# A change to a kernel

A Trainium2 kernel in raw Bass. Each change is traced through the code before it is run; then its result is given, and at the end why.

## The inputs

From the reference program:

~~~python
kernel_name = 'mk_xattn_seq_d1_seqx_r2_027cd3'
~~~

The reference program's inputs, by name, type and shape:

~~~text
x: float32 [8, 224, 512]
ctx_1024: float32 [8, 750, 512]
mask_BxS_bf0: bool [8, 224]
L0_xattn_sa_wqkv: float32 [512, 1536]
L0_xattn_sa_wproj: float32 [512, 512]
L0_xattn_sa_bproj: float32 [512]
L0_xattn_ed_wkv: float32 [512, 1024]
L0_xattn_ed_wq: float32 [512, 512]
L0_xattn_ed_wproj: float32 [512, 512]
L0_xattn_ed_bproj: float32 [512]
L0_xattn_ff_w1: float32 [512, 2048]
L0_xattn_ff_b1: float32 [2048]
L0_xattn_ff_w2: float32 [2048, 512]
L0_xattn_ff_b2: float32 [512]
L0_xattn_ln1_g: float32 [512]
L0_xattn_ln1_b: float32 [512]
L0_xattn_ln2_g: float32 [512]
L0_xattn_ln2_b: float32 [512]
L0_xattn_ln3_g: float32 [512]
L0_xattn_ln3_b: float32 [512]
~~~

## The kernel

This version passes the check below. Parts that the changes do not touch are left out, as marked.

~~~python
from contextlib import ExitStack
import concourse.bass as bass
from concourse import mybir
ALU = mybir.AluOpType
ACT = mybir.ActivationFunctionType
AX_X = mybir.AxisListType.X
F32 = mybir.dt.float32
F32R = mybir.dt.float32r
U8 = mybir.dt.uint8
P = 128
LN_EPS = 1e-5
CTX_TILES = 6
MASKED = -1e30
HI, LO = 0, 1
PASSES = ((HI, HI), (HI, LO), (LO, HI))
class Count:
    def __init__(self, sem, unit=1, primed=0):
        self.sem, self.unit, self.primed = sem, unit, primed
# ... lines 19 to 26 left out
    def load(self, sp, first=0, last=None):
        depth = len(self.stage)
        for n, (src, _) in list(enumerate(self.units))[first:last]:
# ... lines 30 to 32 left out
    def round_hi(self, act, n):
        depth = len(self.stage)
        act.wait_ge(self.landed[n % depth], 16 * (n // depth + 1))
        act.copy(self.units[n][1][:, HI], self.view(self.stage[n % depth])).then_inc(self.hi_done, 1)
    def keep_lo(self, dve, n):
        dve.wait_ge(self.hi_done, n + 1)
        dve.tensor_tensor(self.units[n][1][:, LO], self.view(self.stage[n % len(self.stage)]),
                          self.units[n][1][:, HI].bitcast(F32), ALU.subtract).then_inc(self.lo_done, 1)
# ... lines 41 to 48 left out
        self.part, self.tiles, self.neg_half = part, tiles, neg_half
# ... lines 50 to 57 left out
        self.xhat_done = sem(f"{name}_xhat_done")
    def statistics(self, dve, t, src):
        dve.bn_stats(self.stats[:, t, :], src).then_inc(self.stats_done, 1)
# ... lines 61 to 68 left out
    def inverse_root(self, pool, r):
        pool.wait_ge(self.eps_done, r + 1)
        pool.tensor_tensor(self.rstd[:], self.var_eps[:], self.neg_half[0:self.part, 0:self.tiles],
                           ALU.pow).then_inc(self.rstd_done, 1)
    def normalise(self, dve, r, t, src, dst):
        if t == 0:
            dve.wait_ge(self.rstd_done, r + 1)
        dve.tensor_scalar(dst, src, self.mean_var[:, t, 0:1], self.rstd[:, t:t + 1],
                          ALU.subtract, ALU.mult).then_inc(self.xhat_done, 1)
# ... lines 78 to 81 left out
def product(pe, acc, lhs, rhs):
    steps = [(k, a, b) for k in range(4) for a, b in PASSES]
    for n, (k, a, b) in enumerate(steps):
        mm = pe.matmul(acc, lhs(a, k), rhs(b, k), start=n == 0, stop=n == len(steps) - 1)
    return mm
def feed_forward(nc, top, cn, x, ff_w1, ff_b1, ff_w2, ff_b2, ed_bproj, ln_params, ffn_out):
    B, T, C = x.shape
    FF = ff_w1.shape[1]
    KT, HT, CH = C // P, FF // P, FF // C
# ... lines 91 to 95 left out
        def sem(name):
            return top.enter_context(nc.semaphore("ff_" + name))
        def sb(name, shape, dt):
            return ph.enter_context(nc.sbuf_tensor("ff_" + name, shape, dt))
# ... lines 100 to 107 left out
        xT = sb("xT", [P, 2, KT, TOK], F32R)
# ... lines 109 to 111 left out
        bias = sb("bias", [P, 2, C], F32)
# ... lines 113 to 118 left out
        ln = LayerNorm("ff_ln", lambda n: top.enter_context(nc.semaphore(n)), sb, P, 2, cn["neg_half"])
# ... lines 120 to 133 left out
        ws = WeightSplitter(units, stage, [sem(f"w_landed{i}") for i in range(3)], sem("w_hi"), sem("w_lo"))
# ... lines 135 to 221 left out
                def normalise(g):
                    dve.wait_ge(x_landed, 16 * g + 16)
                    for t in range(2):
                        ln.statistics(dve, t, xin[:, t])
                    ln.variance(dve, g)
                    for t in range(2):
                        ln.normalise(dve, g, t, xin[:, t], xhat[:, t])
# ... lines 229 to 324 left out
def xattn_kernel(nc, x, ctx_in, mask, wqkv, wproj, bproj, ed_wkv, ed_wq, ed_wproj, ed_bproj,
                 ff_w1, ff_b1, ff_w2, ff_b2, ln1_g, ln1_b, ln2_g, ln2_b, ln3_g, ln3_b, out):
    B, T, C = x.shape
    FF = ff_w1.shape[1]
    KT = C // P
# ... lines 330 to 333 left out
    with ExitStack() as top:
        cn = {
            "ident": top.enter_context(nc.sbuf_tensor("ident", [P, P], F32)),
            "columns": top.enter_context(nc.sbuf_tensor("columns", [P, 6 * KT + FF // P], F32)),
            "one": top.enter_context(nc.sbuf_tensor("one", [P, 1], F32)),
            "neg_half": top.enter_context(nc.sbuf_tensor("neg_half", [P, 8], F32)),
            "ident_ready": top.enter_context(nc.semaphore("ident_ready")),
# ... lines 341 to 356 left out
    fill = {0: ("V", 1), 1: ("R", 0), 2: ("R", 1), 3: ("T", 0), 4: ("T", 1), 5: ("Y", 0), 6: ("Q", 0), 7: ("Q", 1),
            8: ("Y", 1),
            9: ("Q", 2), 10: ("Q", 3), 11: ("Y", 2), 12: ("K", 0), 13: ("K", 1), 14: ("Y", 3), 15: ("K", 2),
            17: ("K", 3)}
    items, late = [], []
# ... lines 362 to 369 left out
        late = []
# ... lines 371 to 381 left out
    for item in plan:
# ... lines 383 to 387 left out
        if item[0] in "TQKVPRYE":
# ... lines 389 to 394 left out
        self.items, self.uses = {}, {}
# ... lines 396 to 418 left out
    def sem(self, n):
        return self.sems[n % 2]
# ... lines 421 to 424 left out
def self_attention(nc, top, cn, w_first, ctx_tokens, ctx_landed, ctx_in, x, mask, wqkv, wproj, bproj, ed_wq, ed_wkv, ffn_out, qk_rows, res_out,
                   q2_out):
    B, T, C = x.shape
    KT = C // P
    H, HD, GH = 16, 32, 4
    TQ = T // 2
# ... lines 431 to 434 left out
    with ExitStack() as ph:
        def sem(name):
            return top.enter_context(nc.semaphore("sa_" + name))
        def sb(name, shape, dt):
            return ph.enter_context(nc.sbuf_tensor("sa_" + name, shape, dt))
        def pb(name, shape):
            return ph.enter_context(nc.psum_tensor("sa_" + name, shape, F32))
# ... lines 442 to 447 left out
        res = sb("res", [TQ, 2, C], F32)
        fin = sb("fin", [TQ, 2, C], F32)
        bias = sb("bias", [TQ, C], F32)
        xT = sb("xT", [P, 2, KT, T], F32R)
# ... lines 452 to 460 left out
        maxes = sb("maxes", [TQ, 4, 2], F32)
# ... lines 462 to 466 left out
        oT = sb("oT", [P, 2, KT, T], F32R)
# ... lines 468 to 472 left out
        ps_s = [pb(f"ps_s{i}", [P, 512]) for i in range(2)]
        ps_t = [pb(f"ps_t{i}", [P, 512]) for i in range(2)]
        ps_o = [pb(f"ps_o{i}", [P, 512]) for i in range(2)]
        ps_acc = [pb(f"ps_acc{i}", [P, 512]) for i in range(2)]
# ... lines 477 to 485 left out
        s_psum, max_done, inv_done, recip_done = (sem(n) for n in ("s_psum", "max_done", "inv_done", "recip_done"))
# ... lines 487 to 491 left out
        acc_psum = sem("acc_psum")
        acc_read = Count(sem("acc_read"), primed=2)
# ... lines 494 to 502 left out
        ws = WeightSplitter(units, stage + [rhat_t], [sem(f"w_landed{i}") for i in range(3)], sem("w_hi"),
# ... lines 504 to 520 left out
        with nc.Block() as block:
# ... lines 522 to 624 left out
            def _(act):
                act.sem_inc(acc_read.sem, 2)
                act.sem_inc(exp_done.sem, 2)
                def step(kind, b, items):
# ... lines 629 to 632 left out
                    for name, ids, acc, f, _, _ in items:
# ... lines 634 to 637 left out
                        if name == "exp":
                            act.wait_ge(max_done, 16 * b + (m + 1))
                            for q in range(2):
                                ins = act.activation(prob[:, m % 4, TQ * q:TQ + T * q],
                                                     prob[:, m % 4, TQ * q:TQ + T * q], ACT.Exp,
                                                     bias=maxes[:, m % 4, q:q + 1], scale=-1.0,
# ... lines 644 to 657 left out
                        if name in ("T", "R"):
                            gain = (0 if name == "T" else 2) * KT + 2 * m
                            for k in range(2):
                                ins = act.activation(f_tile(name, f)[:, k], a[:, T * k:T * (k + 1)], ACT.Identity,
                                                     bias=cn["columns"][:, gain + KT + k:gain + KT + k + 1],
                                                     scale=cn["columns"][:, gain + k:gain + k + 1])
# ... lines 664 to 668 left out
                            ins = act.copy(f_tile(name, f) if name == "P" else v[:, m], a[0:TQ, :])
# ... lines 670 to 672 left out
            def _(dve):
# ... lines 674 to 697 left out
                def step(kind, b, items):
# ... lines 699 to 709 left out
                    for name, ids, acc, f, _, s in items:
# ... lines 711 to 771 left out
                        if name == "P":
# ... lines 773 to 777 left out
                            ln2.statistics(dve, m, res[:, m])
# ... lines 779 to 782 left out
            def _(pe):
                def step(kind, b, items):
                    acc0, f0, _, _ = bases(kind, b)
                    use = {(i[0], *i[1]): i[3] for i in items}
                    for name, ids, acc, f, _, _ in items:
                        m = ids[0]
                        if name == "score":
                            if m % 8 == 0:
                                pe.wait_ge(stacked[m // 8], STACKED * b + STACKED)
                            if b > 0 or m >= 2:
                                pe.wait_ge(max_done, 16 * b + (m - 1))
                            for q in range(2):
                                mm = pe.matmul(ps_s[m % 2][0:TQ, T * q:T * q + TQ * (q + 1)],
                                               q_stack[:, m, TQ * q:TQ * (q + 1)], k_stack[:, m, 0:TQ * (q + 1)],
                                               start=True, stop=True)
                            mm.then_inc(s_psum, 1)
                        if name == "probT":
                            pe.wait_ge(exp_done.sem, exp_done.done(16 * b + m))
                            pe.wait_ge(probT_done.sem, probT_done.free(16 * b + m))
                            t, id_q = ps_t[m % 2], cn["ident"][0:TQ, 0:TQ]
                            for n in range(3):
                                mm = pe.transpose(t[0:TQ, TQ * n:TQ * (n + 1)], prob[:, m % 4, TQ * n:TQ * (n + 1)], id_q)
                            mm.then_inc(t_psum, 1)
                        if name == "value":
                            o = ps_o[m % 2]
                            pe.wait_ge(of_done.sem, of_done.free(KT * b + m))
                            pe.wait_ge(recip_done, KT * b + (m + 1))
                            for q in range(2):
                                pe.transpose(o[:, T + TQ * q:T + TQ * (q + 1)], rinv[:, m % 2, q, :],
                                             cn["ident"][0:TQ, 0:TQ])
                            if m == 0:
                                v1 = next(i[2] for i in items if i[:2] == ("V", (1,)))
                                pe.wait_ge(acc_read.sem, acc_read.done(acc0 + v1))
                            pe.wait_ge(probT_done.sem, probT_done.done(16 * b + (GH * m + GH - 1)))
                            for kt, cols in ((0, slice(0, T)), (1, slice(TQ, T))):
                                for j in range(GH):
                                    h = GH * m + j
                                    src = probT[0:TQ, h % 8, 0:T] if kt == 0 else probT[0:TQ, h % 8, T:T + TQ]
                                    mm = pe.matmul(o[HD * j:HD * (j + 1), cols], v[:, kt, HD * h:HD * (h + 1)], src,
                                                   start=kt == 0, stop=kt == 1)
                            mm.then_inc(o_psum, 1)
                        if name not in ("T", "Q", "K", "V", "P", "R", "Y"):
                            continue
                        a = ps_acc[acc % 2]
                        pe.wait_ge(acc_read.sem, acc_read.free(acc0 + acc))
                        if name in ("T", "R"):
                            src = xhat if name == "T" else rhat
                            if m == 0 and name == "T":
                                pe.wait_ge(ln1.xhat_done, 2 * b + 4)
                            if m == 0 and name == "R":
                                pe.wait_ge(ln2.xhat_done, 2 * b)
                            for k in range(2):
                                for t in range(2):
                                    mm = pe.transpose(a[:, T * k + TQ * t:T * k + TQ * (t + 1)],
                                                      src[:, t, P * (2 * m + k):P * (2 * m + k + 1)],
                                                      cn["ident"][0:TQ, 0:TQ])
                        elif name in ("Q", "K", "Y"):
                            src, wt = (rT, w["y"]) if name == "Y" else (xT, w[name.lower()])
                            if m == 0 and name != "K":
                                f_free.wait_done(pe, f0, use["R" if name == "Y" else "T", 1])
                            if kind == "first" and (name, m) == ("Q", 0):
                                pe.wait_ge(ws.lo_done, 2)
                            if kind == "first" and (name, m) == ("K", 0):
                                pe.wait_ge(ws.lo_done, 4)
                            if kind == "body" and (name, m) == ("Y", 0):
                                pe.wait_ge(ws.lo_done, 10)
                            mm = product(pe, a[:, 0:T], lambda c, k: wt[:, c, k, P * m:P * (m + 1)],
                                         lambda c, k: src[:, c, k, :])
                        else:
                            src, wt = (xT, w["v"]) if name == "V" else (oT, w["p"])
                            if (kind, name, m) in (("first", "V", 0), ("body0", "P", 0)):
                                pe.wait_ge(ws.lo_done, 6 if name == "V" else 8)
                            if name == "P" and m == 0:
                                pe.wait_ge(olo_done.sem, olo_done.done(KT * b + KT - 1))
                            mm = product(pe, a[0:TQ, :], lambda c, k: src[:, c, k, TQ * m:TQ * (m + 1)],
                                         lambda c, k: wt[:, c, k, :])
# ... lines 859 to 868 stand in the diff
            for part, i in enumerate(slots):
                if there:
# ... lines 871 to 936 stand in the diff
    KT = C // P
    HD, GH = 32, 4
    H = C // HD
    TQ = T // 2
    NT = CTX_TILES
    JT = J // NT
    JH = J // 2
    JP = JH + 1
    STACK_Q, STACK_K = (HI, LO, HI), (HI, HI, LO)
    KS = 3 * HD
    KM = KS + 2
    STACKED_K, STACKED_Q, STACKED_M = 16 * 3, 16 * 3, 16 * 2
    UNITS, SCORES, PAIRS, SUMS, XT = 12, 16, 3, 5, 8
    with ExitStack() as ph:
        def sem(name):
            return top.enter_context(nc.semaphore("ca_" + name))
        def sb(name, shape, dt):
            return ph.enter_context(nc.sbuf_tensor("ca_" + name, shape, dt))
        def pb(name):
            return ph.enter_context(nc.psum_tensor("ca_" + name, [P, 512], F32))
        wk = w_first
        wv = sb("wv", [P, 2, KT, C], F32R)
        wp = sb("wp", [P, KT, C], F32)
        xs = ctx_tile[0:JT]
        xT = sb("xT", [P, 2, KT, 2, JP], F32R)
        f32 = sb("f32", [P, 2, JH], F32)
        keys = sb("keys", [P, 2, 2, JP], F32R)
        k_stack = sb("k_stack", [KM, H, 2, JP], F32R)
# ... lines 965 to 976 stand in the diff
        ps_o = pb("ps_o")
        ps_acc = [pb(f"ps_acc{i}") for i in range(2)]
        shift = sb("shift", [JT, NT], F32)
        ln = LayerNorm("ca_ln", lambda n: top.enter_context(nc.semaphore(n)), sb, JT, NT, cn["neg_half"])
        res_landed, wp_landed, out_stored = sem("res_landed"), sem("wp_landed"), sem("out_stored")
# ... lines 982 to 988 stand in the diff
        acc_read = [sem(f"acc_read{i}") for i in range(2)]
        khi_done, mhi_done, xhi_done, xlo_done, shift_done = (
            sem(n) for n in ("khi_done", "mhi_done", "xhi_done", "xlo_done", "shift_done"))
        stage_t = probT[:].rearrange("p r h a t -> p (r h a t)")
        stage = [stage_t[:, 2 * C * i:2 * C * (i + 1)].rearrange("p (k n) -> p k n", k=2) for i in range(2)]
# ... lines 994 to 1006 stand in the diff
            @block.sync
            def _(sp):
                tokens = lambda a, b: a[b].rearrange("(t p) c -> p t c", p=TQ)
                ws.load(sp)
                sp.dma_start(wp[:], ed_wproj.rearrange("(k p) n -> p k n", p=P)).then_inc(wp_landed, 16)
                for item in plan:
                    name = item[0]
                    if name == "queries":
                        G = item[1]
                        b, g = G // KT, G % KT
                        if b > 0:
                            sp.wait_ge(p_psum, UNITS * (G - KT + 1))
# ... lines 1019 to 1025 stand in the diff
                            wait_acc_read(sp, place["K", G, a])
                        if G >= KT:
                            sp.wait_ge(p_psum, UNITS * (G - KT + 1))
                        for c, half in enumerate(STACK_K):
                            sp.dma_start(k_stack[HD * c:HD * (c + 1), GH * g:GH * (g + 1)].bitcast(F32),
                                         keys[:, half].bitcast(F32)).then_inc(k_stacked[g], 16)
# ... lines 1032 to 1038 stand in the diff
                    if name == "context":
                        b = item[1]
                        wait_acc_psum(sp, place["T", b - 1, KT - 1, 0])
                        wait_acc_psum(sp, place["T", b - 1, KT - 1, 1])
                        sp.dma_start(xs[:], ctx_in[b].rearrange("(p t) c -> p t c", t=NT)).then_inc(ctx_landed, 16)
                    if name == "result":
# ... lines 1045 to 1047 left out
                        sp.dma_start(res[:], tokens(res_out, b)).then_inc(res_landed, 16)
                    if name == "store":
                        b = item[1]
                        for m in range(2):
                            wait_acc_read(sp, place["E", b, m])
                        sp.dma_start(tokens(out, b), res[:]).then_inc(out_stored, 16)
                sp.wait_ge(out_stored, 16 * B)
# ... lines 1055 to 1101 stand in the diff
                        act.wait_ge(p_psum, UNITS * G + u + 1)
                        if u % GH == 0 and step >= PAIRS:
                            act.wait_ge(value_done, step - PAIRS + 1)
                            act.wait_ge(partial_done, sums_of(G - 1, u // GH))
                        act.activation(probT[0:JT, step % PAIRS, u % GH].rearrange("p a t -> p (a t)"),
# ... lines 1107 to 1125 stand in the diff
                            act.wait_ge(k_stacked[(G - 1) % KT], STACKED_K * ((G - 1) // KT + 1))
# ... lines 1127 to 1143 stand in the diff
                    if tiles[0] == 0:
                        dve.wait_ge(ctx_landed, 16 * b + 16)
                    for t in tiles:
                        ln.statistics(dve, t, xs[:, t])
                    if tiles[-1] == NT - 1:
                        ln.variance(dve, b)
                def offset(b):
                    dve.wait_ge(ln.rstd_done, b + 1)
# ... lines 1152 to 1217 stand in the diff
                def half_product(part, acc, lhs, rhs):
                    for k in (2 * part, 2 * part + 1):
# ... lines 1220 to 1231 stand in the diff
                            pe.wait_ge(exp_done, n - 1)
                        for i in range(2):
                            t = 2 * pair + i
                            mm = pe.matmul(ps_p[n % 2][0:JT, T * i:T * (i + 1)],
                                           k_stack[:, h, t // 3, JT * (t % 3):JT * (t % 3 + 1)], q_stack[:, h, :],
                                           start=True, stop=True)
# ... lines 1238 to 1250 stand in the diff
                        _, G, pair = item
                        b, step = G // KT, PAIRS * G + pair
                        pe.wait_ge(exp_done, GH * (step + 1))
# ... lines 1254 to 1260 stand in the diff
                                h = GH * (G % KT) + j
# ... lines 1262 to 1273 stand in the diff
                        if (g, a, part) == (0, 0, 0):
                            pe.wait_ge(xlo_done, XT * (b + 1))
                        mm = half_product(part, acc[:, 0:JP], lambda c, k: wk[:, c, k, P * g:P * (g + 1)],
                                          lambda c, k: xT[:, c, k, a, :])
                    if name == "V":
                        _, b, t, part = item
                        if (b, t, part) == (0, 0, 0):
                            pe.wait_ge(ws.lo_done, 2)
                        mm = half_product(part, acc[0:JT, :],
                                          lambda c, k: xT[:, c, k, t // 3, JT * (t % 3):JT * (t % 3 + 1)],
                                          lambda c, k: wv[:, c, k, :])
                    if name == "T":
                        _, b, m, a = item
                        if (m, a) == (0, 0):
                            pe.wait_ge(ln.xhat_done, NT * (b + 1))
                        for t in range(3):
                            mm = pe.transpose(acc[:, JT * t:JT * (t + 1)], xs[:, 3 * a + t, P * m:P * (m + 1)],
                                              ident[0:JT, 0:JT])
                    if name == "E":
                        _, b, m, part = item
# ... lines 1294 to 1316 stand in the diff
    "ln1_g", "ln1_b", "ln2_g", "ln2_b", "ln3_g", "ln3_b")]
def kernel(**inputs):
    import numpy as _np
    import concourse.bacc as _bacc
# ... lines 1321 to 1324 left out
    for name in _INS:
        a = _np.ascontiguousarray(inputs[name])
        arrays[f"in_{name}_dram"] = a
        args.append(nc.dram_tensor(f"in_{name}_dram", a.shape, _mybir.dt.from_np(a.dtype), kind="ExternalInput").ap())
# ... lines 1329 to 1332 left out
~~~

## The check

Each version is built for the chip and then run in the instruction-level simulator with its race detector on. The run must end, and the outputs must be finite and agree with the reference within bounds. A version can fail by a data race, a semaphore race, a deadlock, NaN or inf, wrong values, a read of memory that it has not written, or a refusal by the build. The simulator fills memory that was never written with NaN and refuses most reads of bytes that still belong to an earlier tile. The race detector takes semaphore waits and drains, with what follows from them, as order. Queue order serves between TensorE's matmuls and transposes, except in the row-tile case below; on another engine it does not order a compute instruction's write after an earlier compute instruction's read, whatever the distance. It also counts as data races, when nothing orders them, two engines on one PSUM bank and 32-partition quadrant, reads included; two matmuls from different row tiles of one tiling mode into one bank and quadrant; and two Pool instructions in which different Q7 cores both read or both write the same 16 partitions, the cores being counted from each operand's start partition. A wait on an engine's compute instruction covers its earlier compute instructions. Most reads of SBUF or PSUM bytes last written under another tensor's name are refused, padding included.

## Change 1, to the kernel above

~~~diff
--- before.py
+++ after.py
@@ -859,10 +859,12 @@
                         mm.then_inc(acc_psum, 1)
                 plans.run(pe, step)
 SLOTS = 12
+NORMALISE = (1, 3, 5, 7, 9, 10)
+STATISTICS = ((0, 5), (0, 7), (0, 9), (0, 11), (1, 0), (1, 1))
 def plan_cross_attention(B):
     NG = 4 * B
-    items = []
-    for s in range(-1, NG + 5):
+    items, late = [], []
+    for s in range(-1, NG + 6):
         g, b = s % 4, s // 4
         fill = {i: [] for i in range(SLOTS)}
         def put(slots, item, there):
@@ -871,66 +873,77 @@
                     fill[i].append(item + (part,))
         keys, now = 0 <= s < NG, 0 <= b < B
         if g == 0:
-            put((0, 1), ("E", b - 2, 0), 0 <= b - 2 < B)
-            put((2, 3), ("E", b - 2, 1), 0 <= b - 2 < B)
-            put((4, 6), ("K", s, 0), keys)
-            put((7, 8), ("K", s, 1), keys)
-            put((10, 11), ("V", b, 0), now)
-        elif g < 3:
+            put((0, 0, 1, 1), ("E", b - 2, 0), 0 <= b - 2 < B)
+            put((2, 3), ("K", s, 0), keys)
+            put((4, 5), ("K", s, 1), keys)
+            put((7, 9), ("V", b, 0), now)
+        elif g == 1:
             put((0, 1), ("K", s, 0), keys)
             put((2, 3), ("K", s, 1), keys)
-            put((4, 6), ("V", b, 2 * g - 1), now)
-            put((8, 10), ("V", b, 2 * g), now)
+            put((4, 5), ("V", b, 1), now)
+            put((6, 6, 7, 7), ("E", b - 2, 1), 0 <= b - 2 < B)
+            put((8, 9), ("V", b, 2), now)
+        elif g == 2:
+            put((0, 1), ("K", s, 0), keys)
+            put((2, 3), ("K", s, 1), keys)
+            put((5, 6), ("V", b, 3), now)
+            put((8, 9), ("V", b, 4), now)
         else:
-            put((0, 1), ("V", b, 5), now)
-            put((2, 3), ("K", s, 0), keys)
-            put((4, 5), ("K", s, 1), keys)
-            for n, i in enumerate((6, 7, 7, 8, 9, 10, 11, 11)):
+            put((0, 1), ("K", s, 0), keys)
+            put((2, 3), ("K", s, 1), keys)
+            put((4, 5), ("V", b, 5), now)
+            for n in range(8):
                 if b + 1 < B:
-                    fill[i].append(("T", b + 1, n // 2, n % 2))
+                    fill[4 + n].append(("T", b + 1, n % 4, n // 4))
         for i in range(SLOTS):
+            scores = []
+            if 0 <= s - 1 < NG and 4 <= i:
+                scores = [("score", s - 1, 2 * (i - 4) + a) for a in range(2)]
             if 0 <= s - 3 < NG:
                 items.append(("prob", s - 3, i))
+            if i == 2 and 0 <= s - 2 < NG:
+                items.append(("M", s - 2))
+            items += scores[:1]
+            items += fill[i]
+            items += late
+            late = [("T_rest",) + item[1:4] for item in fill[i] if item[0] == "T"]
+            items += [(item[0] + "_rest",) + item[1:3] for item in fill[i] if item[0] + str(item[3]) in ("K1", "E3")]
             if i == 3 and 0 <= s - 4 < NG:
-                items.append(("value", s - 4, 2))
-            items += fill[i]
-            if i == 4 and 0 <= s - 4 < NG:
-                items.append(("gather", s - 4))
+                items += [("value", s - 4, 2), ("D", s - 4)]
+            items += scores[1:]
+            if i == SLOTS - 1 and 0 <= s - 1 < NG:
+                items.append(("negate", s - 1))
             if i == 3 and keys:
                 items.append(("queries", s))
-            if i == 5 and 0 <= s - 2 < NG:
-                items.append(("M", s - 2))
-            if 0 <= s - 1 < NG and 3 <= i <= 10:
-                items += [("score", s - 1, 2 * (i - 3) + a) for a in range(2)]
-                if i == 10:
-                    items.append(("negate", s - 1))
-            if i in (7, 11) and 0 <= s - 3 < NG:
-                items.append(("value", s - 3, (i - 7) // 4))
-            if i == 11 and 0 <= s - 4 < NG:
-                items.append(("D", s - 4))
-            items += [("K_lo",) + item[1:3] for item in fill[i] if item[0] == "K" and item[3] == 1]
+            if i in (7, 10) and 0 <= s - 3 < NG:
+                items.append(("value", s - 3, (i - 7) // 3))
             if now and b + 1 < B:
-                if g == 1 and i < 3:
-                    items.append(("statistics", b + 1, i))
-                if g == 2 and i == 0:
+                if (g, i) in STATISTICS:
+                    items.append(("statistics", b + 1, STATISTICS.index((g, i))))
+                if g == 1 and i == 9:
                     items.append(("offset", b + 1))
-                if g == 2 and i in (0, 2, 4, 7, 8, 9):
-                    items.append(("normalise", b + 1, (0, 2, 4, 7, 8, 9).index(i)))
+                if g == 2 and i in NORMALISE:
+                    items.append(("normalise", b + 1, NORMALISE.index(i)))
         if g == 3 and b + 2 < B:
             items.append(("context", b + 2))
-        if g == 0 and 0 <= b - 2 < B:
+        if g == 1 and 0 <= b - 2 < B:
             items.append(("store", b - 2))
-        if g == 1 and 0 <= b - 1 < B:
+        if g == 2 and 0 <= b - 1 < B:
             items.append(("result", b - 1))
     return items
-def acc_numbers(plan):
-    place = {}
+def bank_numbers(plan):
+    acc, scores, used, taken = {}, {}, [0, 0], [-1, -1]
+    product = lambda item: item[:4] if item[0] == "T" else item[:3]
+    ends = {product(item): n for n, item in enumerate(plan) if item[0] in "KVET"}
     for item in plan:
-        if item[0] in ("K", "V", "E"):
-            place.setdefault(item[:-1], len(place))
-        elif item[0] in ("T", "M", "D"):
-            place[item] = len(place)
-    return place
+        if item[0] in "KVET" and product(item) not in acc:
+            bank = taken.index(min(taken))
+            acc[product(item)] = bank, used[bank]
+            used[bank] += 1
+            taken[bank] = ends[product(item)]
+        elif item[0] in ("score", "M"):
+            scores[item] = len(scores)
+    return acc, scores
 def cross_attention(nc, top, cn, w_first, ctx_tile, ctx_landed, ctx_in, ed_wkv, ed_wproj, res_out, q2_out, out):
     B, T, C = out.shape
     J = ctx_in.shape[1]
@@ -965,12 +978,12 @@
         q_stack = sb("q_stack", [KM, H, T], F32R)
         v = sb("v", [JT, 2, NT, C], F32)
         probT = sb("probT", [P, PAIRS, GH, 2, T], F32)
-        partial = sb("partial", [JT, 2, GH, T], F32)
+        partial = sb("partial", [JT, GH, T], F32)
         ones = sb("ones", [JT, HD], F32)
         maxes = sb("maxes", [TQ, 2, GH, 2], F32)
         negmax = sb("negmax", [TQ, 2, GH], F32)
         mrow = sb("mrow", [GH, 2, T], F32R)
-        oT = sb("oT", [P, KT, T], F32)
+        oT = sb("oT", [P, 2, KT, T], F32)
         res = sb("res", [TQ, 2, C], F32)
         ps_p = [pb(f"ps_p{i}") for i in range(2)]
         ps_s = [pb(f"ps_s{i}") for i in range(3)]
@@ -982,7 +995,7 @@
         k_stacked = [sem(f"k_stacked{g}") for g in range(KT)]
         q_stacked = [sem(f"q_stacked{g}") for g in range(KT)]
         m_stacked, constants_ready = sem("m_stacked"), sem("constants_ready")
-        s_psum, max_done, neg_done = sem("s_psum"), sem("max_done"), sem("neg_done")
+        s_psum, s_read, neg_done, d_psum = sem("s_psum"), sem("s_read"), sem("neg_done"), sem("d_psum")
         p_psum, exp_done, value_done = sem("p_psum"), sem("exp_done"), sem("value_done")
         partial_done, o_read, inv_done = sem("partial_done"), sem("o_read"), sem("inv_done")
         acc_psum = [sem(f"acc_psum{i}") for i in range(2)]
@@ -994,13 +1007,13 @@
         ws = WeightSplitter(weight_halves(ed_wkv[:, C:2 * C], wv), stage, [sem(f"w_landed{i}") for i in range(2)],
                             sem("w_hi"), sem("w_lo"))
         plan = plan_cross_attention(B)
-        place = acc_numbers(plan)
+        place, s_place = bank_numbers(plan)
         def acc_of(item):
-            return place[item[:-1] if item[0] in ("K", "V", "E") else item]
-        def wait_acc_psum(eng, n):
-            eng.wait_ge(acc_psum[n % 2], n // 2 + 1)
-        def wait_acc_read(eng, n):
-            eng.wait_ge(acc_read[n % 2], n // 2 + 1)
+            return place[item[:4] if item[0] == "T" else item[:3]]
+        def wait_acc_psum(eng, where):
+            eng.wait_ge(acc_psum[where[0]], where[1] + 1)
+        def wait_acc_read(eng, where):
+            eng.wait_ge(acc_read[where[0]], where[1] + 1)
         def sums_of(G, pair):
             return SUMS * G + 2 * pair + 1
         with nc.Block() as block:
@@ -1019,7 +1032,7 @@
                         for c, half in enumerate(STACK_Q):
                             sp.dma_start(q_stack[HD * c:HD * (c + 1), GH * g:GH * (g + 1), :].bitcast(F32),
                                          q2_out[b, half, g].rearrange("(j d) t -> d j t", d=HD)).then_inc(q_stacked[g], 16)
-                    if name == "K_lo" and item[2] == 1:
+                    if name == "K_rest" and item[2] == 1:
                         G = item[1]
                         g = G % KT
                         for a in range(2):
@@ -1032,7 +1045,7 @@
                     if name == "M":
                         G = item[1]
                         g = G % KT
-                        wait_acc_read(sp, acc_of(item))
+                        sp.wait_ge(s_read, s_place[item] + 1)
                         for half in (HI, LO):
                             sp.dma_start(q_stack[KS + half:KS + half + 1, GH * g:GH * (g + 1), :].bitcast(F32),
                                          mrow[:, half].bitcast(F32)).then_inc(m_stacked, 16)
@@ -1055,47 +1068,42 @@
             @block.gpsimd
             def _(pool):
                 pool.memset(xT[:, :, :, :, JH:JP].bitcast(F32), 0.0).then_inc(constants_ready, 1)
+                ln.inverse_root(pool, 0)
+                pool.wait_ge(ln.xhat_done, NT)
                 pool.wait_ge(constants_ready, 1)
+                pool.memset(ones[:], 1.0).then_inc(constants_ready, 1)
+                pool.wait_ge(constants_ready, 2)
                 pool.memset(k_stack[KS:KM].bitcast(F32), 1.0).then_inc(constants_ready, 1)
-                pool.wait_ge(constants_ready, 2)
-                pool.memset(ones[:], 1.0).then_inc(constants_ready, 1)
-                ln.inverse_root(pool, 0)
+                pool.wait_ge(constants_ready, 3)
                 for item in plan:
                     name = item[0]
-                    if name == "T":
-                        _, b, m, a = item
-                        n = XT * b + 2 * m + a
-                        wait_acc_read(pool, place[item])
-                        pool.tensor_tensor(xT[:, LO, m, a, 0:JH], f32[:, n % 2], xT[:, HI, m, a, 0:JH].bitcast(F32),
-                                           ALU.subtract).then_inc(xlo_done, 1)
                     if name == "prob" and item[2] % GH == GH - 1:
                         _, G, u = item
-                        pair, total = u // GH, partial[:, G % 2]
+                        pair, total = u // GH, partial[:]
                         half = lambda a: probT[0:JT, (PAIRS * G + pair) % PAIRS, :, a]
                         pool.wait_ge(exp_done, UNITS * G + u + 1)
                         if pair == 0:
-                            if G >= 2:
-                                wait_acc_psum(pool, place["D", G - 2])
+                            if G >= 1:
+                                pool.wait_ge(d_psum, G)
                             pool.tensor_tensor(total, half(0), half(1), ALU.add).then_inc(partial_done, 1)
                         else:
                             for a in range(2):
                                 pool.wait_ge(partial_done, sums_of(G, pair - 1) + a)
                                 pool.tensor_tensor(total, total, half(a), ALU.add).then_inc(partial_done, 1)
-                    if name == "statistics" and item[2] == 2:
+                    if name == "statistics" and item[2] == NT - 1:
                         ln.inverse_root(pool, item[1])
             @block.scalar
             def _(act):
                 def normalise(b, t):
                     if t == 0:
-                        act.wait_ge(shift_done, b + 1)
+                        act.wait_ge(shift_done, b)
                     act.activation(xs[:, t], xs[:, t], ACT.Identity, bias=shift[:, t:t + 1], scale=ln.rstd[:, t:t + 1])\
                         .then_inc(ln.xhat_done, 1)
-                for t in range(NT):
-                    normalise(0, t)
-                for u in range(2):
-                    ws.round_hi(act, u)
                 for item in plan:
                     name = item[0]
+                    if item == ("K", 0, 0, 0):
+                        for u in range(2):
+                            ws.round_hi(act, u)
                     if name == "prob":
                         _, G, u = item
                         step = PAIRS * G + u // GH
@@ -1107,19 +1115,19 @@
                                        ps_p[u % 2][0:JT, 0:2 * T], ACT.Exp).then_inc(exp_done, 1)
                     if name == "normalise":
                         normalise(item[1], item[2])
-                    if name == "gather":
-                        G = item[1]
-                        act.wait_ge(value_done, PAIRS * (G + 1))
-                        if G >= KT and G % KT == 0:
-                            wait_acc_psum(act, place["E", G // KT - 1, 1])
-                        act.copy(oT[:, G % KT], ps_o[:, 0:T]).then_inc(o_read, 1)
-                    if name not in ("K", "V", "T", "M"):
+                    if name == "M":
+                        G, n = item[1], s_place[item]
+                        act.wait_ge(s_psum, n + 1)
+                        if G > 0:
+                            act.wait_ge(m_stacked, STACKED_M * G)
+                        act.copy(mrow[:, HI], ps_s[n % 3][0:GH, 0:T]).then_inc(mhi_done, 1)
+                    if name not in ("K", "V", "T"):
                         continue
                     if name in ("K", "V") and item[-1] == 0:
                         continue
-                    n = acc_of(item)
-                    acc = ps_acc[n % 2]
-                    wait_acc_psum(act, n)
+                    bank, n = acc_of(item)
+                    acc = ps_acc[bank]
+                    wait_acc_psum(act, (bank, n))
                     if name == "K":
                         _, G, a, _ = item
                         if a == 0 and G > 0:
@@ -1127,17 +1135,18 @@
                         act.copy(keys[:, HI, a], acc[:, 0:JP]).then_inc(khi_done, 1)
                     if name == "V":
                         _, b, t, _ = item
-                        act.copy(v[:, b % 2, t], acc[0:JT, :]).then_inc(acc_read[n % 2], 1)
+                        act.copy(v[:, b % 2, t], acc[0:JT, :]).then_inc(acc_read[bank], 1)
                     if name == "T":
                         _, b, m, a = item
                         act.activation(xT[:, HI, m, a, 0:JH], acc[:, 0:JH], ACT.Identity,
                                        bias=cn["columns"][:, 3 * KT + m:3 * KT + m + 1],
                                        scale=cn["columns"][:, 2 * KT + m:2 * KT + m + 1]).then_inc(xhi_done, 1)
-                    if name == "M":
-                        G = item[1]
-                        if G > 0:
-                            act.wait_ge(m_stacked, STACKED_M * G)
-                        act.copy(mrow[:, HI], acc[0:GH, 0:T]).then_inc(mhi_done, 1)
+                        t = XT * b + 4 * a + m
+                        if t >= 2:
+                            act.wait_ge(xlo_done, t - 1)
+                        act.activation(f32[:, t % 2], acc[:, 0:JH], ACT.Identity,
+                                       bias=cn["columns"][:, 3 * KT + m:3 * KT + m + 1],
+                                       scale=cn["columns"][:, 2 * KT + m:2 * KT + m + 1]).then_inc(acc_read[bank], 1)
             @block.vector
             def _(dve):
                 def statistics(b, tiles):
@@ -1152,66 +1161,63 @@
                     dve.scalar_tensor_tensor(shift[:], ln.mean_var[:, :, 0], -1.0, ln.rstd[:], ALU.mult, ALU.mult)\
                         .then_inc(shift_done, 1)
                 statistics(0, range(NT))
-                offset(0)
-                for u in range(2):
-                    ws.keep_lo(dve, u)
+                for t in range(NT):
+                    ln.normalise(dve, 0, t, xs[:, t], xs[:, t])
                 for item in plan:
                     name = item[0]
+                    if item == ("K", 0, 0, 0):
+                        for u in range(2):
+                            ws.keep_lo(dve, u)
                     if name == "score":
                         _, G, u = item
-                        dve.wait_ge(s_psum, SCORES * G + u + 1)
+                        n = s_place[item]
+                        dve.wait_ge(s_psum, n + 1)
                         j, q, a = u // 4, (u // 2) % 2, u % 2
                         if u == 0 and G > 0:
                             dve.wait_ge(neg_done, G)
-                        dve.tensor_reduce(maxes[:, q, j, a:a + 1], ps_s[(SCORES * G + u) % 3][0:TQ, 0:JH],
-                                          AX_X, ALU.max).then_inc(max_done, 1)
+                        dve.tensor_reduce(maxes[:, q, j, a:a + 1], ps_s[n % 3][0:TQ, 0:JH],
+                                          AX_X, ALU.max).then_inc(s_read, 1)
                     if name == "negate":
                         G = item[1]
-                        dve.wait_ge(max_done, SCORES * (G + 1))
+                        dve.wait_ge(s_read, s_place["score", G, SCORES - 1] + 1)
                         dve.tensor_reduce(negmax[:], maxes[:], AX_X, ALU.max, negate=True)\
                             .then_inc(neg_done, 1)
                     if name == "statistics":
-                        statistics(item[1], range(2 * item[2], 2 * item[2] + 2))
+                        statistics(item[1], [item[2]])
                     if name == "offset":
                         offset(item[1])
-                    if name not in ("K_lo", "T", "M", "D", "E"):
-                        continue
-                    if name == "E" and item[-1] == 0:
-                        continue
-                    n = place[("K",) + item[1:]] if name == "K_lo" else acc_of(item)
-                    acc = ps_acc[n % 2]
-                    if name == "K_lo":
-                        _, G, a = item
-                        dve.wait_ge(khi_done, 2 * G + a + 1)
-                        dve.tensor_tensor(keys[:, LO, a], acc[:, 0:JP], keys[:, HI, a].bitcast(F32), ALU.subtract)\
-                            .then_inc(acc_read[n % 2], 1)
-                    if name == "T":
-                        _, b, m, a = item
-                        t = XT * b + 2 * m + a
-                        dve.wait_ge(xhi_done, t + 1)
-                        if t >= 2:
-                            dve.wait_ge(xlo_done, t - 1)
-                        dve.tensor_scalar(f32[:, t % 2], acc[:, 0:JH], cn["columns"][:, 2 * KT + m:2 * KT + m + 1],
-                                          cn["columns"][:, 3 * KT + m:3 * KT + m + 1], ALU.mult, ALU.add)\
-                            .then_inc(acc_read[n % 2], 1)
                     if name == "M":
-                        G = item[1]
+                        G, n = item[1], s_place[item]
                         dve.wait_ge(mhi_done, G + 1)
-                        dve.tensor_tensor(mrow[:, LO], acc[0:GH, 0:T], mrow[:, HI].bitcast(F32),
-                                          ALU.subtract).then_inc(acc_read[n % 2], 1)
+                        dve.tensor_tensor(mrow[:, LO], ps_s[n % 3][0:GH, 0:T], mrow[:, HI].bitcast(F32),
+                                          ALU.subtract).then_inc(s_read, 1)
                     if name == "D":
                         G = item[1]
-                        wait_acc_psum(dve, n)
-                        dve.wait_ge(o_read, G + 1)
-                        dve.reciprocal(acc[:, 0:T], acc[:, 0:T]).then_inc(inv_done, 1)
+                        dve.wait_ge(d_psum, G + 1)
+                        b, g = G // KT, G % KT
+                        if b >= 2 and g == 0:
+                            wait_acc_psum(dve, place["E", b - 2, 1])
+                        dve.reciprocal(oT[:, b % 2, g], ps_o[:, T:2 * T]).then_inc(inv_done, 1)
                         dve.wait_ge(inv_done, G + 1)
-                        dve.tensor_tensor(oT[:, G % KT], oT[:, G % KT], acc[:, 0:T], ALU.mult)\
-                            .then_inc(acc_read[n % 2], 1)
-                    if name == "E":
-                        _, b, m, _ = item
-                        wait_acc_psum(dve, n)
+                        dve.tensor_tensor(oT[:, b % 2, g], ps_o[:, 0:T], oT[:, b % 2, g], ALU.mult).then_inc(o_read, 1)
+                    if name == "K_rest":
+                        _, G, a = item
+                        bank, n = place["K", G, a]
+                        dve.wait_ge(khi_done, 2 * G + a + 1)
+                        dve.tensor_tensor(keys[:, LO, a], ps_acc[bank][:, 0:JP], keys[:, HI, a].bitcast(F32),
+                                          ALU.subtract).then_inc(acc_read[bank], 1)
+                    if name == "T_rest":
+                        _, b, m, a = item
+                        wait_acc_read(dve, place["T", b, m, a])
+                        dve.tensor_tensor(xT[:, LO, m, a, 0:JH], f32[:, (XT * b + 4 * a + m) % 2],
+                                          xT[:, HI, m, a, 0:JH].bitcast(F32), ALU.subtract).then_inc(xlo_done, 1)
+                    if name == "E_rest":
+                        _, b, m = item
+                        bank, n = place["E", b, m]
+                        wait_acc_psum(dve, (bank, n))
                         dve.wait_ge(res_landed, 16 * (b + 1))
-                        dve.tensor_tensor(res[:, m], acc[0:TQ, :], res[:, m], ALU.add).then_inc(acc_read[n % 2], 1)
+                        dve.tensor_tensor(res[:, m], ps_acc[bank][0:TQ, :], res[:, m], ALU.add)\
+                            .then_inc(acc_read[bank], 1)
             @block.tensor
             def _(pe):
                 ident = cn["ident"]
@@ -1220,12 +1226,14 @@
                         for i, (a, b) in enumerate(PASSES):
                             mm = pe.matmul(acc, lhs(a, k), rhs(b, k), start=(k, i) == (0, 0), stop=(k, i) == (3, 2))
                     return mm
-                pe.wait_ge(constants_ready, 3)
+                pe.wait_ge(constants_ready, 1)
                 for item in plan:
                     name = item[0]
                     if name == "prob":
                         _, G, u = item
                         n, h, pair = UNITS * G + u, GH * (G % KT) + u % GH, u // GH
+                        if n == 0:
+                            pe.wait_ge(constants_ready, 3)
                         if u == 0:
                             pe.wait_ge(m_stacked, STACKED_M * (G + 1))
                         if n >= 2:
@@ -1238,13 +1246,13 @@
                         mm.then_inc(p_psum, 1)
                     if name == "score":
                         _, G, u = item
-                        n, j, q, a = SCORES * G + u, u // 4, (u // 2) % 2, u % 2
+                        n, j, q, a = s_place[item], u // 4, (u // 2) % 2, u % 2
                         h = GH * (G % KT) + j
                         if u == 0:
                             pe.wait_ge(k_stacked[G % KT], STACKED_K * (G // KT + 1))
                             pe.wait_ge(q_stacked[G % KT], STACKED_Q * (G // KT + 1))
                         if n >= 3:
-                            pe.wait_ge(max_done, n - 2)
+                            pe.wait_ge(s_read, n - 2)
                         pe.matmul(ps_s[n % 3][0:TQ, 0:JP], q_stack[0:KS, h, TQ * q:TQ * (q + 1)],
                                   k_stack[0:KS, h, a, :], start=True, stop=True).then_inc(s_psum, 1)
                     if name == "value":
@@ -1254,7 +1262,7 @@
                         if pair == 0:
                             if G > 0:
                                 pe.wait_ge(o_read, G)
-                            wait_acc_read(pe, place["V", b, NT - 1])
+                        wait_acc_read(pe, place["V", b, 2 * pair + 1])
                         for i in range(2):
                             t = 2 * pair + i
                             for j in range(GH):
@@ -1262,12 +1270,27 @@
                                 mm = pe.matmul(ps_o[HD * j:HD * (j + 1), 0:T], v[:, b % 2, t, HD * h:HD * (h + 1)],
                                                probT[0:JT, step % PAIRS, j, i], start=t == 0, stop=t == NT - 1)
                         mm.then_inc(value_done, 1)
-                    if name not in ("K", "V", "T", "E", "M", "D"):
+                    if name == "M":
+                        G, n = item[1], s_place[item]
+                        pe.wait_ge(neg_done, G + 1)
+                        if n >= 3:
+                            pe.wait_ge(s_read, n - 2)
+                        for q in range(2):
+                            mm = pe.transpose(ps_s[n % 3][0:GH, TQ * q:TQ * (q + 1)], negmax[:, q], ident[0:TQ, 0:TQ])
+                        mm.then_inc(s_psum, 1)
+                    if name == "D":
+                        G = item[1]
+                        pe.wait_ge(partial_done, SUMS * (G + 1))
+                        for j in range(GH):
+                            mm = pe.matmul(ps_o[HD * j:HD * (j + 1), T:2 * T], ones[:], partial[:, j],
+                                           start=True, stop=True)
+                        mm.then_inc(d_psum, 1)
+                    if name not in ("K", "V", "T", "E"):
                         continue
-                    n = acc_of(item)
-                    acc = ps_acc[n % 2]
-                    if n >= 2 and (name in "TMD" or item[-1] == 0):
-                        wait_acc_read(pe, n - 2)
+                    bank, n = acc_of(item)
+                    acc = ps_acc[bank]
+                    if n >= 1 and (name == "T" or item[-1] == 0):
+                        wait_acc_read(pe, (bank, n - 1))
                     if name == "K":
                         _, G, a, part = item
                         b, g = G // KT, G % KT
@@ -1294,23 +1317,11 @@
                         if (b, m, part) == (0, 0, 0):
                             pe.wait_ge(wp_landed, 16)
                         if (m, part) == (0, 0):
-                            wait_acc_read(pe, place["D", KT * b + KT - 1])
-                        for g in (2 * part, 2 * part + 1):
-                            mm = pe.matmul(acc[0:TQ, :], oT[:, g, TQ * m:TQ * (m + 1)], wp[:, g, :],
-                                           start=g == 0, stop=g == KT - 1)
-                    if name == "M":
-                        G = item[1]
-                        pe.wait_ge(neg_done, G + 1)
-                        for q in range(2):
-                            mm = pe.transpose(acc[0:GH, TQ * q:TQ * (q + 1)], negmax[:, q], ident[0:TQ, 0:TQ])
-                    if name == "D":
-                        G = item[1]
-                        pe.wait_ge(partial_done, SUMS * (G + 1))
-                        for j in range(GH):
-                            mm = pe.matmul(acc[HD * j:HD * (j + 1), 0:T], ones[:], partial[:, G % 2, j],
-                                           start=True, stop=True)
-                    if name in "TMD" or item[-1] == 1:
-                        mm.then_inc(acc_psum[n % 2], 1)
+                            pe.wait_ge(o_read, KT * (b + 1))
+                        mm = pe.matmul(acc[0:TQ, :], oT[:, b % 2, part, TQ * m:TQ * (m + 1)], wp[:, part, :],
+                                       start=part == 0, stop=part == KT - 1)
+                    if name == "T" or item[-1] == (3 if name == "E" else 1):
+                        mm.then_inc(acc_psum[bank], 1)
 _PRE = "L0_xattn_"
 _INS = ["x", "ctx_1024", "mask_BxS_bf0"] + [_PRE + n for n in (
     "sa_wqkv", "sa_wproj", "sa_bproj", "ed_wkv", "ed_wq", "ed_wproj", "ed_bproj", "ff_w1", "ff_b1", "ff_w2", "ff_b2",
~~~

### Trace

1. The diff in order.
   - The plan: new slot tables, E in four parts, T with `m = n % 4, a = n // 4`, new `T_rest`, `K_rest` and `E_rest`, and `range(-1, NG + 6)`.
   - `bank_numbers` replaces the alternating accumulator numbers. Scores and M share one numbering over `ps_s`.
   - `partial` loses its double buffer and `oT` gains one. `s_read` and `d_psum` replace `max_done`.
   - Pool: memsets reordered around `inverse_root`, T's low half moved away, and partial guarded by `d_psum`.
   - ACT: gather removed, M reads `ps_s`, T writes `f32`, and batch 0 is no longer normalised there.
   - DVE: normalises batch 0, takes T_rest, and D reads `ps_o`.
   - PE: M goes into `ps_s`, D into `ps_o[:, T:2T]`, and E takes one k per part.

2. Space. `oT` gains KT*T*4 bytes per partition and `partial` loses GH*T*4. With KT = GH = 4 the net is zero. `ps_o` needs 2T columns; `ps_p` already holds `0:2 * T` in the same 512-column bank.

3. Plan, first trips. s = -1 gives g = 3, b = -1: T(0,m,a) in slots 4 to 11, then context 1. T number t = 4a+m has its T_rest one slot later, after T number t+1. The last T_rest(0,3,1) falls in s = 0 slot 0, before K(0,0) in slot 2. The last trip s = NG+5 gives g = 1, b-2 = B-1: E(B-1,1) in slots 6 and 7, then the store. Nothing is cut off. "result" b-1 stands at 4b+2, after store b-2 at 4b+1 and before E(b-1) at 4b+4.

4. Do the banks stay exclusive? In g = 3 slot 4, V5 part 0 opens bank X with `taken` = index of its part 1. T0 takes the other bank, Y. In slot 5, after V5 part 1, T1 finds Y's end smaller and takes Y, and T2 takes X. PE waits `acc_read` for (bank, n-1) at T or at part 0. `acc_psum` fires at T, at part 1 for K and V, and at part 3 for E. Each product has one reader increment: ACT for V and T (second activation), DVE for K_rest and E_rest. Product n+1 is written only after reader n, so increments by two engines are ordered and no threshold can be met by another one. Lookup keys `("K",G,a)`, `("V",b,t)`, `("E",b,m)` and `("T",b,m,a)` all match `product`.

5. T(b+1) overwrites `xT` while V(b,5) part 1 is still to come. Is that a race? V5 reads `t // 3` = 1, while T0 to T3 write a = 0. T4, the first with a = 1, is in slot 8, after V5 on PE. ACT waits for its `acc_psum`, which covers the earlier matmuls. Readers of a = 0 (K up to slot 3, V0 to V2) precede T0 on PE. The order of m and a closes this.

6. `f32`: at t, ACT waits `xlo_done` t-1, so T_rest of t-2 is finished. T_rest waits for T's `acc_read`, whose increment sits on the second ACT instruction and covers the HI write too. K at (0,0,0) waits `xlo_done` XT*(b+1). T_rest(t-2) precedes T(t) in the plan, so no cycle arises.

7. Batch 0 normalisation on DVE, in place in `xs`. The wait on `rstd_done` 1 follows Pool's wait on `eps_done`, which covers the statistics reads. Later `variance(1)` writes `mean_var` after DVE has read it. Does something order that? `statistics(1)` waits `ctx_landed` 32, which SP issued after T(0) on PE, which waited `xhat_done` 6. Closed. ACT's normalise(1) waits `shift_done` 1, and offset(1) is its first increment. Therefore ACT cannot supply any of the first six increments of `xhat_done`.

8. Pool constants. The pad of `xT` is count 1, ones is 2 and `k_stack` is 3. `k_stack[KS:KM]` starts at partition 96, so its core differs from the one that handles those partitions in ones and rstd. The waits on `constants_ready` 2 and `xhat_done` NT come between. The wait on 3 precedes the loop. PE waits 1 before K and 3 before prob 0. Value and D come later on PE.

9. Scores and M. For G, scores occupy slots 4 to 11 of s = G+1. Score 15 precedes negate, and M is in slot 2 of s = G+2. DVE and PE both walk the same numbers. PE at n waits `s_read` n-2, so read n-3 of the same bank among three is done. M is read by ACT, then by DVE after `mhi_done`, and only DVE increments. SP waits that count, then sends both halves; ACT reuses `mrow` after `m_stacked` 32*G. `negmax` is rewritten by negate(G+1) after DVE handled M(G), which stands behind PE's transposes.

10. `ps_o`. value(G,2) and D(G) are neighbours in s = G+4 slot 3. D's `start=True` clears bits of the same bank in each quadrant; the Trainium skill's PSUM page says data stays, and the value groups have already stopped. DVE waits `d_psum` G+1, which covers the value matmuls. It takes the reciprocal into `oT`, waits `inv_done`, and multiplies with one PSUM input. value(G+1,0), in slot 7, waits `o_read` G+1. No PE write meets a DVE read.

11. `partial`: Pool at prob(G,3) waits `d_psum` G, given by D(G-1) in slot 3 of the same s. D(G-1) needs `partial_done` 5G, finished by the previous round's prob 11. exp u = 8 needs value(G-1,2), also from slot 3; exp u = 4 needs value(G-1,1) from the previous slot 10. No cycle.

12. `oT` and E. E(b) waits `o_read` 4(b+1); D(4b+3) is in s = 4b+7 and E in s = 4b+8. DVE at b >= 2, g = 0 waits `acc_psum` of E(b-2,1), from s = 4b+1, before its write at s = 4b+4. Parts 0 to 3 run k = 0 to 3 with start and stop at the ends.

13. `v` and startup weights. value pair p waits for V(b,2p+1), read in order by ACT, hence 2p too. V5 is in slot 5 of s = 4b+3, ahead of pair 2 in the next s. round_hi and keep_lo come at K(0,0,0), before V0 in slot 7, which waits `lo_done` 2. The stage in `probT` is overwritten only by exp at s = 3, behind those reads.

14. The riskiest new accesses are the early overwrite of `xT` beside V5 and D in the value bank. The first is closed by `n % 4, n // 4`, the second by `pe.wait_ge(o_read, G)` with `d_psum`. Left-out lines of variance and "result" remain unseen, and the printed lines give no failure. The forecast is a pass.

Verdict before the run: it passes the check (chance of passing: 88 in 100).

### Result

The version passed the check. It also gave the right result on a Trainium2 chip.

## Why change 1 passed

A near version deadlocked:

~~~text
DeadlockException: Deadlock detected!
simulate(): machine quiescent with 5 timeline(s) still parked — deadlock:
  The program has branches, so an instruction said to be still to come may never run.
  Core 0: SP is stuck at I-18304 (UnconditionalBranch, just after kernel.py:1061): ca_out_stored (Sem192) is 112 and must be >= 128. Everything found on this core that adds to it has run; SP I-9105 (DMACopy, kernel.py:1066) is the last in program order.
[cut]
~~~

From that version to this one:

~~~diff
--- before.py
+++ after.py
@@ -865,5 +865,5 @@
     NG = 4 * B
     items, late = [], []
-    for s in range(-1, NG + 5):
+    for s in range(-1, NG + 6):
         g, b = s % 4, s // 4
         fill = {i: [] for i in range(SLOTS)}
~~~

The easiest break is the tail of the plan. The change moves the second half of E to `elif g == 1` as `("E", b - 2, 1)` and the store to `if g == 1 and 0 <= b - 2 < B`. The last batch, b - 2 = B - 1, therefore needs s = 4(B+1) + 1 = NG + 5. `range(-1, NG + 6)` ends exactly there.

The near version stops at `range(-1, NG + 5)`, whose last trip is s = NG + 4 with g = 0. It still plans E(B-1, 0), but neither E(B-1, 1) nor the last store. SP then meets `sp.wait_ge(out_stored, 16 * B)`. The message says `ca_out_stored` is 112 and must be at least 128: with B = 8, seven stores of 16 have run and the eighth is in no plan. Every DMA that adds to it has run, so SP waits for ever. The message gives SP's wait as the unmet one; the other four timelines are likely parked at the end of the block behind it.

Before the change, E and the store both stood at g = 0, so NG + 5 was enough. The deciding rule comes from the code and the message: a wait's threshold must not exceed what the issued instructions add. The other new accesses hold through the orders in the plan and waits such as `pe.wait_ge(o_read, G)`.

The trace in hindsight. Step 3 decided the case: it ran the last trip, s = NG+5, found E(B-1,1) and the store there, and so closed what the near version breaks. It did not compute the final `16 * B`, which is 128 against 112 with one store missing. Steps 4 to 6 and 9 to 13 recount correctly, for example D(4b+3) at s = 4b+7 and E(b) from s = 4b+8. Step 7 leans on left-out variance lines, and step 8 takes it that `ones` and `rstd` reach partition 96, which JT = J // NT = 750 // 6 = 125 confirms. The pass settles the doubt about unseen lines for the simulator, and the separate chip result shows right values on that run.

To carry over. When a change moves the last work of a software pipeline to a later step, run the last trip by hand for the last batch, and compare the number of stores planned with the final wait's threshold.
